# A change to a kernel

A Trainium2 kernel in raw Bass. Each change is traced through the code before it is run; then its result is given, and at the end why.

## The inputs

From the reference program:

~~~python
kernel_name = 'mk_flamingo_gated_d4_seqx_r8_60f9cd'
~~~

The reference program's inputs, by name, type and shape:

~~~text
x: float32 [16, 128, 256]
ctx_1024: float32 [16, 128, 128]
fside_BxSx2_0: float32 [16, 128, 2]
mask_BxS2_bf1: bool [16, 128]
g_xattn: float32 [4]
g_ffn: float32 [4]
L0_xattn_Wq: float32 [256, 256]
L0_xattn_Wkv: float32 [128, 512]
L0_xattn_Wout: float32 [256, 256]
L0_xattn_bout: float32 [256]
L0_ffn_w1: float32 [704, 256]
L0_ffn_w2: float32 [256, 704]
L0_ffn_w3: float32 [704, 256]
L1_xattn_Wq: float32 [256, 2048]
L1_xattn_Wk: float32 [128, 1024]
L1_xattn_Wv: float32 [128, 1024]
L1_xattn_Wo: float32 [2048, 256]
L1_ffn_ln1_w: float32 [256]
L1_ffn_ln2_w: float32 [256]
L1_ffn_Wq: float32 [256, 256]
L1_ffn_Wk: float32 [256, 256]
L1_ffn_Wv: float32 [256, 256]
L1_ffn_Wo: float32 [256, 256]
L1_ffn_A: float32 [256, 16]
L1_ffn_B: float32 [16, 1024]
L1_ffn_W_in_base: float32 [1024, 256]
L1_ffn_W_up_base: float32 [1024, 256]
L1_ffn_W_down: float32 [256, 1024]
L2_xattn_Wq: float32 [256, 2048]
L2_xattn_Wk: float32 [128, 2048]
L2_xattn_Wv: float32 [128, 2048]
L2_xattn_Wo: float32 [2048, 256]
L2_xattn_gq: float32 [128]
L2_xattn_gk: float32 [128]
L2_ffn_w_gate: float32 [1024, 256]
L2_ffn_w_up: float32 [1024, 256]
L2_ffn_w_down: float32 [256, 1024]
L3_xattn_Wq: float32 [256, 256]
L3_xattn_bq: float32 [256]
L3_xattn_Wk: float32 [128, 256]
L3_xattn_bk: float32 [256]
L3_xattn_Wv: float32 [128, 256]
L3_xattn_bv: float32 [256]
L3_xattn_Wkv_dca: float32 [128, 512]
L3_xattn_bkv_dca: float32 [512]
L3_xattn_qn_w: float32 [16]
L3_xattn_qn_b: float32 [16]
L3_xattn_kn_w: float32 [16]
L3_xattn_kn_b: float32 [16]
L3_xattn_kn_dca_w: float32 [16]
L3_xattn_kn_dca_b: float32 [16]
L3_xattn_Wo: float32 [256, 256]
L3_xattn_bo: float32 [256]
L3_ffn_router_w: float32 [256, 8]
L3_ffn_w1: float32 [8, 256, 1024]
L3_ffn_w2: float32 [8, 512, 256]
L3_ffn_w_gate: float32 [256, 1024]
L3_ffn_w_up: float32 [256, 1024]
L3_ffn_w_down: float32 [1024, 256]
~~~

## The kernel

This version passes the check below. Parts that the changes do not touch are left out, as marked.

~~~python
from contextlib import ExitStack
import numpy as np
import concourse.bass as bass
from concourse import mybir
ALU = mybir.AluOpType
ACT = mybir.ActivationFunctionType
F32 = mybir.dt.float32
BF16 = mybir.dt.bfloat16
F32R = mybir.dt.float32r
U8 = mybir.dt.uint8
I32 = mybir.dt.int32
AX = mybir.AxisListType.X
BATCH, TOK, DIM, CDIM = 16, 128, 256, 128
P = 128
KD = DIM // P
GROUP = 4
TURNS = BATCH // GROUP
# ... lines 18 to 31 left out
UNIT = 2 * KD * UH + UH // P * DIM
# ... lines 33 to 47 left out
class Count:
    def __init__(self, sem):
        self.sem, self.base, self.per, self.turns = sem, 1, 0, 0
    def begin(self, per, turns=TURNS):
        self.base += self.per * self.turns
        self.per, self.turns = per, turns
    def at(self, i, n):
        return i * self.per + (self.base + n)
def build(nc, x_in, ctxT_in, ctx_in, pos_in, mrow_in, mcol_in, gates_in, weights, wo_in, modb_in, experts_in, rows_in, rows_out, out):
    with ExitStack() as ctx:
        def sb(name, shape, dt=F32):
            return ctx.enter_context(nc.sbuf_tensor(name, shape, dt))
        def count(name):
            return Count(ctx.enter_context(nc.semaphore(name)))
# ... lines 62 to 72 left out
        MHALF = sb("MHALF", [P, 64])
# ... lines 74 to 79 left out
        HELD = sb("HELD", [P, 1])
        LNM, LNV, LNR = (sb(n, [P, BATCH]) for n in ("LNM", "LNV", "LNR"))
        arenas = ExitStack()
        WREG = [arenas.enter_context(nc.sbuf_tensor(f"WREG{r}", [P, max(WIDTH[r:ROUTED:2])], F32)) for r in range(2)]
        PS = [ctx.enter_context(nc.psum_tensor(f"PS{b}", [P, 512], F32)) for b in range(8)]
# ... lines 85 to 91 stand in the diff
        xn_ready, xnT_ps, xnT_sb = count("xn_ready"), count("xnT_ps"), count("xnT_sb")
        copied = count("copied")
        ctx_loaded = count("ctx_loaded")
        qk_ps, v_ps, qk_pad, qkT_ps, qkT_sb, v_sb = (count(n) for n in ("qk_ps", "v_ps", "qk_pad", "qkT_ps", "qkT_sb", "v_sb"))
        s_ps, s_sub, p_exp, p_norm, pT_ps, pT_sb, av_ps = (count(n) for n in ("s_ps", "s_sub", "p_exp", "p_norm", "pT_ps", "pT_sb", "av_ps"))
        o_tok, oT_ps, oT_sb, out_ps, x_done = (count(n) for n in ("o_tok", "oT_ps", "oT_sb", "out_ps", "x_done"))
        gu_ps, silu_done, h_done, down_ps = (count(n) for n in ("gu_ps", "silu_done", "h_done", "down_ps"))
        sq_done = count("sq_done")
        p_sum = count("p_sum")
        av_sb, avT_ps, qk_read = count("av_sb"), count("avT_ps"), count("qk_read")
# ... lines 102 to 109 left out
        q_ps, qT_sb, q_sums = count("q_ps"), count("qT_sb"), count("q_sums")
        k_ps, k_sq, k_var, k_rstd, k_scaled, kT_ps, kT_sb = (count(n) for n in ("k_ps", "k_sq", "k_var", "k_rstd", "k_scaled", "kT_ps", "kT_sb"))
        ctx_hi, ctx_lo, wk_hi, wk_lo, wq_hi, wq_lo = (count(n) for n in ("ctx_hi", "ctx_lo", "wk_hi", "wk_lo", "wq_hi", "wq_lo"))
        def plain(name):
# ... lines 114 to 125 left out
        STEPS = 256
# ... lines 127 to 129 left out
        class Chain:
# ... lines 131 to 135 left out
            def settle(self):
                self.eng.wait_ge(self.cnt.sem, self.cnt.at(self.i, self.n))
# ... lines 138 to 140 left out
            def close(self):
                self.settle()
                self.eng.sem_inc(self.cnt.sem, STEPS - self.n)
# ... lines 144 to 155 left out
                sp.dma_start(WREG[s % 2][:, a:b], weights[s][:, a:b]).then_inc(w_loaded[s].sem, 16)
        def begin(turns, **per):
            for name, n in per.items():
# ... lines 159 to 165 stand in the diff
                from_here()
            for k in range(n):
                ch.step(dve.bn_stats(LNS[:, k, :], X[:, bass.ds(b + k, 1), :].rearrange("p a d -> p (a d)")))
            ch.settle()
            from_here()
            for k in range(n):
                ch.step(dve.bn_aggr(LNA[:, k, :], LNS[:, k, :]))
            ch.settle()
            dve.tensor_scalar(LNV[:, bass.ds(b, n)], LNA[:, 0:n, 1], 1e-5, None, ALU.add).then_inc(ln_var.sem, 1)
# ... lines 175 to 182 stand in the diff
                     out_ps=out_ps, x_done=x_done, gu_ps=gu_ps, silu_done=silu_done, h_done=h_done,
                     down_ps=down_ps, sq_done=sq_done, gained=gained, zeroed=zeroed, p_sum=p_sum, av_sb=av_sb, avT_ps=avT_ps, qk_read=qk_read, s_max=s_max, m_pad=m_pad, mT_ps=mT_ps, mT_sb=mT_sb,
                     st_ps=st_ps, ctx_loaded=ctx_loaded, q_ps=q_ps, qT_sb=qT_sb, q_sums=q_sums,
# ... lines 186 to 188 left out
        def first_block():
            begin(1, dve_step=STEPS, act_step=STEPS, pool_step=STEPS, p_exp=1, s_sub=1, ln_var=TURNS)
# ... lines 191 to 196 left out
            with nc.Block() as block:
                @block.sync
                def _(sp):
                    sp.dma_start(pos, pos_in).then_inc(inputs_loaded.sem, 16)
                    sp.dma_start(mcol8, mcol_in).then_inc(inputs_loaded.sem, 16)
                    sp.dma_start(gates[:, :], gates_in).then_inc(inputs_loaded.sem, 16)
                    for g in range(TURNS):
                        part = slice(g * GROUP, (g + 1) * GROUP)
                        sp.dma_start(X[:, part, :], x_in[:, part, :]).then_inc(x_loaded[g], 16)
                    load_weights(sp, 0)
# ... lines 207 to 232 left out
                def _(dve):
# ... lines 234 to 248 left out
                    for g in range(TURNS):
                        dve.wait_ge(x_loaded[g], 16)
                        ln_stats(dve, ch, g * GROUP, GROUP)
# ... lines 252 to 254 left out
                def _(act):
                    act.wait_ge(s_sub.sem, s_sub.at(0, 1))
                    nc.scalar.activation(SINCOS[:, :, :, :], ang, ACT.Sin).then_inc(act_step.sem, 1)
# ... lines 258 to 267 stand in the diff
            XQT = XNT[:, 0, :].bitcast(BF16).rearrange("p (k t) -> p k t", k=KD)
            with nc.Block() as block:
                if prefetch is not None:
                    @block.sync
                    def _(sp):
                        load_weights(sp, prefetch)
                if loads is not None:
                    block.sync(loads)
# ... lines 276 to 282 stand in the diff
                        elif kind != "plain":
                            ch.step(ins)
                    if rms:
                        ch.settle()
                        for b in range(BATCH):
                            if b >= 2:
                                dve.wait_ge(dve_step.sem, dve_step.at(0, BATCH + 2 * (b - 1)))
                            ch.step(dve.tensor_tensor_reduce(SQ[:, b % 2, :], XN[:, b, :], XN[:, b, :], 1.0, 0.0,
# ... lines 291 to 294 left out
                        dve.tensor_scalar(var[:, :], aux[:, :], 1.0 / DIM, 1e-6, ALU.mult, ALU.add).then_inc(rstd_in.sem, 1)
                        dve.wait_ge(rstd_out.sem, rstd_out.at(0, 1))
# ... lines 297 to 300 left out
                    if quant:
# ... lines 302 to 307 left out
                        for b in range(BATCH):
                            ch.step(dve.tensor_scalar(XN[:, b, :], XN[:, b, :], rinv[:, b:b + 1], MAGIC, ALU.mult, ALU.add))
                        ch.settle()
                        for g in range(TURNS):
                            part = XN[:, g * GROUP:(g + 1) * GROUP, :]
# ... lines 313 to 319 stand in the diff
                        pool.tensor_tensor(rstd[:, :], var[:, :], MHALF[:, 0:BATCH], ALU.pow).then_inc(rstd_out.sem, 1)
                @block.tensor
                def _(pe):
                    for g in range(TURNS):
                        pe.wait_ge(xn_ready.sem, xn_ready.at(g, 1))
                        for k in range(KD):
                            if g >= 2:
                                pe.wait_ge(xnT_sb.sem, xnT_sb.at(g - 2, k + 1))
                            for b in range(GROUP):
                                ins = pe.transpose(PS[2 * (g % 2) + k][:, b * P:(b + 1) * P],
                                                   XN[:, g * GROUP + b, k * P:(k + 1) * P], IDENT[:, :])
                            ins.then_inc(xnT_ps.sem, 1)
                @block.scalar
                def _(act):
                    dst = XQT if quant else XNT
                    for g in range(TURNS):
                        for k in range(KD):
                            act.wait_ge(xnT_ps.sem, xnT_ps.at(g, k + 1))
                            act.copy(dst[:, k, g * GT:(g + 1) * GT], PS[2 * (g % 2) + k][:, :]).then_inc(xnT_sb.sem, 1)
        def small_attention(s, tg, NH, HD, kind, MODT=None):
            seg, causal = kind == "dca", kind == "causal"
            SL = 4 * HD
            PER = P // SL
            NS = NH // 4
            MR = 3 * HD
            NM = 4 if seg else 2
            V = 64 if seg else 32
            NG = NH * V // 512
            PERG = NS // NG
            segs = ((0, MAIN), (MAIN, TOK)) if seg else ((0, TOK),)
# ... lines 350 to 356 stand in the diff
            else:
                OFF.update(copy_x=-16, project=-13, heads=-12, pads=-7, turn_av=2 * NS + 2, attended=2 * NS + 2,
                           turn_out=2 * NS + 5, out=2 * NS + 6, add=2 * NS + 7, stats=2 * NS + 7)
            LATEST = max(OFF[n] for n in ("add", "mod") if n in OFF)
            LASTP = BATCH - 1 + LATEST // NS
            FIRSTP = OFF["project"] // NS
            LOOP0 = 6
            LOOPS = (BATCH + FIRSTP - LOOP0) // 3
            AVT = PS[5] if NS == 8 else PS[6]
# ... lines 366 to 372 stand in the diff
            with nc.Block() as block:
                xs = tile("xs", [P, 3, KD, TOK])
                cs = None if causal else tile("cs", [P, 3, len(segs), TOK])
# ... lines 376 to 392 left out
                centred = WREG[s % 2][:, 0:(KD + 4) * DIM].rearrange("p (h e) -> p h e", e=HD) if seg else None
                cmean = tile("cmean", [P, (KD + 4) * DIM // HD]) if seg else None
                obias = None if causal else w(s, "bo")
                wq, wo = wk(s, "wq", KD), wk(s, "wo", KD)
                def slot_ops(beta, u):
                    for stage, count_ in STAGES:
                        for n in range(count_):
                            back, at = divmod(OFF[stage] + n, NS)
                            if at == u:
# ... lines 402 to 408 stand in the diff
                    return part[:, :, 0:HD]
                def values_in_psum():
                    if seg:
                        return PS[7][:, :].rearrange("p (a h e) -> p h a e", a=2, h=NH)
                    return PS[7][:, 0:DIM].rearrange("p (h e) -> p h e", h=NH)
                def run(eng, stages, start_of_period=None, end_of_period=None):
# ... lines 415 to 434 left out
                def _(sp):
                    if not causal:
                        sp.wait_ge(pool_step.sem, pool_step.at(0, VINIT))
# ... lines 438 to 455 left out
                def _(pool):
# ... lines 457 to 476 left out
                    def stats(b, n, r):
                        ln_rstd(pool, ln_var.at(b, 1), b, 1)
# ... lines 479 to 483 left out
                def _(pe):
# ... lines 485 to 497 left out
                    def project(b, n, r):
# ... lines 499 to 513 left out
                    def value(b, n, r):
# ... lines 515 to 567 left out
                    def score(b, u, r):
# ... lines 569 to 582 left out
                        for c in range(4):
                            for n in slots:
                                j, half = n % PER, n // PER
                                rows = slice(SL * j, SL * j + MR)
# ... lines 587 to 590 left out
                    def score_t(b, u, r):
# ... lines 592 to 603 left out
                        for c in range(4):
                            for n in (u, u + 1):
                                j, half = n % PER, n // PER
                                rows = slice(SL * j, SL * j + MR + NM)
# ... lines 608 to 649 left out
                    def turn_out(b, n, r):
# ... lines 651 to 684 left out
                def _(dve):
# ... lines 686 to 733 left out
                    chain = [None]
# ... lines 735 to 744 left out
                    def heads(b, n, r):
# ... lines 746 to 781 left out
                    def pads(b, n, r):
# ... lines 783 to 871 left out
                    def stats(b, n, r):
                        ln_stats(dve, chain[0], b, 1, [(x_done, x_done.at(b, 1))])
                    def start_of_period(beta):
                        chain[0] = Chain(dve, dve_step, beta - FIRSTP + seg)
                    def end_of_period(beta):
# ... lines 877 to 879 left out
                def _(act):
                    act.wait_ge(pool_step.sem, pool_step.at(0, VINIT))
                    def heads(b, n, r):
# ... lines 883 to 898 left out
                    def value(b, n, r):
# ... lines 900 to 918 left out
                    def turn_out(b, n, r):
# ... lines 920 to 930 left out
        def folded_attention(s, tg):
            W, STEP = 2, 8
# ... lines 933 to 984 left out
            with nc.Block() as block:
                @block.sync
                def _(sp):
                    sp.dma_start(mraw, mrow_in).then_inc(mask_loaded.sem, 16)
                    for i in range(turns):
                        if i >= 2:
                            sp.wait_ge(s_ps.sem, s_ps.at(i - 2, STEP))
                            sp.wait_ge(copied.sem, copied.at(i - 2, 1))
                        if i:
                            sp.wait_ge(ctx_loaded.sem, ctx_loaded.at(i - 1, 16))
                            sp.wait_ge(raw_loaded[0].sem, raw_loaded[0].at(i - 1, 16))
                        sp.dma_start(CS[:, i % 2, :, :], ctxT_in[:, i * W:(i + 1) * W, :]).then_inc(ctx_loaded.sem, 16)
                        sp.dma_start(CR[:, i % 2, :, :], ctx_in[:, i * W:(i + 1) * W, :]).then_inc(raw_loaded[0].sem, 16)
                        if i == 1:
                            sp.wait_ge(v_ps.sem, v_ps.at(0, UNITS))
                            load_weights(sp, 3)
                @block.gpsimd
                def _(pool):
                    pool.wait_ge(gained.sem, gained.at(0, 1))
                    def x_low(i, n, r):
# ... lines 1005 to 1023 left out
                    def stats(i, n, r):
                        ln_rstd(pool, ln_var.at(i, 1), i * W, W)
                    run(pool, dict(normalise=(normalise, STEP), x_low=(x_low, 1), ctx_mask=(ctx_mask, 1), stats=(stats, 1)))
                @block.tensor
                def _(pe):
# ... lines 1029 to 1100 left out
                    def project_out(i, t, r):
# ... lines 1102 to 1115 left out
                def _(dve):
# ... lines 1117 to 1122 left out
                    chain = [None]
# ... lines 1124 to 1138 left out
                    def probs_low(i, t, r):
# ... lines 1140 to 1159 left out
                    def stats(i, n, r):
                        ln_stats(dve, chain[0], i * W, W, [(x_done, x_done.at(i, 1))])
                    def start_of_period(beta):
                        chain[0] = Chain(dve, dve_step, beta - FIRST)
                    def end_of_period(beta):
# ... lines 1165 to 1169 left out
                def _(act):
# ... lines 1171 to 1174 left out
                    def x_high(i, n, r):
                        if not (isinstance(i, int) and i < 2):
                            act.wait_ge(q_ps.sem, q_ps.at(i - 2, STEP))
                        act.copy(XHI[:, r, :, :], XNT[:, :, bass.ds(i * WT, WT)]).then_inc(x_hi.sem, 1)
                    def queries(i, u, r):
                        part, half = divmod(u, 2)
                        act.wait_ge(q_ps.sem, q_ps.at(i, u + 1))
# ... lines 1182 to 1185 left out
                        act.copy(QT[:, part % 2, 2 * half:2 * half + 2, :].rearrange("p h t -> p (h t)"),
                                 PS[6 + u % 2][:, :]).then_inc(qT_sb.sem, 1)
# ... lines 1188 to 1190 left out
                    def probs_high(i, t, r):
                        act.wait_ge(pT_ps.sem, pT_ps.at(i, t + 1))
                        if t >= 2:
                            act.wait_ge(av_ps.sem, av_ps.at(i, t - 1))
                        elif not (isinstance(i, int) and i == 0):
                            act.wait_ge(av_ps.sem, av_ps.at(i - 1, STEP + t - 1))
                        act.copy(PHI[:, t % 2, :], PS[2][:, :]).then_inc(o_tok.sem, 1)
                    def high(i, t, r):
                        act.wait_ge(av_ps.sem, av_ps.at(i, t + 1))
                        if t >= 2:
                            act.wait_ge(out_ps.sem, out_ps.at(i, t - 1))
                        elif not (isinstance(i, int) and i == 0):
                            act.wait_ge(out_ps.sem, out_ps.at(i - 1, STEP + t - 1))
                        act.copy(UHI[:, t % 2, :], PS[3][:, :]).then_inc(oT_sb.sem, 1)
                    run(act, dict(probs_high=(probs_high, STEP), high=(high, STEP), exponent=(exponent, STEP),
                                  queries=(queries, STEP), x_high=(x_high, 1)))
        def normed_attention(s, tg):
            W, STEP = 2, 8
            turns = BATCH // W
            WT = W * TOK
            UNITS = 8
# ... lines 1212 to 1222 stand in the diff
            LOOP0, LOOPS = 2, (turns - 4) // 2
            wq, wkeys, wvT = w(s, "wq"), w(s, "wk"), w(s, "wvT")
            WO = WREG[1][:, 0:16 * DIM].rearrange("p (h n) -> p h n", h=16)
# ... lines 1226 to 1272 left out
            with nc.Block() as block:
                @block.sync
                def _(sp):
                    for i in range(turns):
                        if i >= 2:
                            sp.wait_ge(ctx_lo.sem, ctx_lo.at(i - 2, 1))
                            sp.wait_ge(copied.sem, copied.at(i - 2, 1))
                        if i:
                            sp.wait_ge(ctx_loaded.sem, ctx_loaded.at(i - 1, 16))
                            sp.wait_ge(raw_loaded[0].sem, raw_loaded[0].at(i - 1, 16))
                        sp.dma_start(CT[:, i % 2, :, :], ctxT_in[:, i * W:(i + 1) * W, :]).then_inc(ctx_loaded.sem, 16)
                        sp.dma_start(CR[:, i % 2, :, :], ctx_in[:, i * W:(i + 1) * W, :]).then_inc(raw_loaded[0].sem, 16)
                        if i == 1:
                            sp.wait_ge(v_ps.sem, v_ps.at(0, UNITS))
                            load_weights(sp, 5)
                @block.gpsimd
                def _(pool):
# ... lines 1290 to 1293 left out
                    def x_low(i, n, r):
# ... lines 1295 to 1297 left out
                    def ctx_low(i, n, r):
# ... lines 1299 to 1301 left out
                    def rows_low(i, n, r):
# ... lines 1303 to 1305 left out
                    def query_rstd(i, u, r):
                        if not (isinstance(i, int) and i == 0):
                            pool.wait_ge(p_exp.sem, p_exp.at(i - 1, u // 2 * 2 + 2))
                        pool.wait_ge(rstd_in.sem, rstd_in.at(i, u + 1))
                        pool.tensor_tensor(qrstd[:, u, :], qvar[:, u, :], MHALF[:, 0:4], ALU.pow).then_inc(rstd_out.sem, 1)
                    def key_rstd(i, t, r):
                        pool.wait_ge(k_var.sem, k_var.at(i, t + 1))
                        pool.tensor_tensor(krstd[:, t % 2, :], kvar[:, t % 2, :], MHALF[:, 0:4], ALU.pow).then_inc(k_rstd.sem, 1)
                    def normalise(i, t, r):
                        pool.wait_ge(p_sum.sem, p_sum.at(i, t + 1))
# ... lines 1316 to 1325 stand in the diff
                    pe.wait_ge(wo_loaded[1].sem, 16)
                    for n in range(UNITS):
# ... lines 1328 to 1334 left out
                    def queries(i, u, r):
# ... lines 1336 to 1345 left out
                        ins.then_inc(q_ps.sem, 1)
# ... lines 1347 to 1397 left out
                    def project_out(i, t, r):
# ... lines 1399 to 1409 left out
                    run(pe, dict(scores=(scores, STEP), turn_keys=(turn_keys, STEP), values=(values, STEP), queries=(queries, STEP),
                                 keys=(keys, STEP), turn_probs=(turn_probs, STEP), query_sums=(query_sums, STEP),
                                 project_out=(project_out, STEP)))
                @block.vector
                def _(dve):
# ... lines 1415 to 1421 left out
                    chain = [None]
                    def query_var(i, u, r):
# ... lines 1424 to 1428 left out
                    def key_sums(i, t, r):
# ... lines 1430 to 1451 left out
                    def probs_low(i, t, r):
                        dve.wait_ge(o_tok.sem, o_tok.at(i, t + 1))
                        earlier(dve, av_ps, i, t, 2)
                        dve.tensor_tensor(PLO[:, t % 2, :], PS[2][:, :], PHI[:, t % 2, :].bitcast(F32),
                                          ALU.subtract).then_inc(pT_sb.sem, 1)
                    def low(i, t, r):
                        dve.wait_ge(oT_sb.sem, oT_sb.at(i, t + 1))
                        earlier(dve, out_ps, i, t, 2)
                        dve.tensor_tensor(ULO[:, t % 2, :], PS[3][:, :], UHI[:, t % 2, :].bitcast(F32),
                                          ALU.subtract).then_inc(av_sb.sem, 1)
                    def add(i, n, r):
                        dve.wait_ge(out_ps.sem, out_ps.at(i, STEP))
# ... lines 1464 to 1477 stand in the diff
                    for n in range(UNITS):
                        act.copy(part_of(WQH, n), part_of(wq, n)).then_inc(wq_hi.sem, 1)
# ... lines 1480 to 1483 left out
                    def x_high(i, n, r):
                        if not (isinstance(i, int) and i < 2):
                            act.wait_ge(q_ps.sem, q_ps.at(i - 2, STEP))
                        act.copy(XHI[:, r, :, :], XNT[:, :, bass.ds(i * WT, WT)]).then_inc(x_hi.sem, 1)
# ... lines 1488 to 1492 left out
                    def rows_high(i, n, r):
                        act.wait_ge(raw_loaded[0].sem, raw_loaded[0].at(i, 16))
                        if not (isinstance(i, int) and i < 2):
                            act.wait_ge(av_ps.sem, av_ps.at(i - 2, STEP))
                        act.copy(CRH[:, r, :, :], CR[:, r, :, :]).then_inc(xn_ready.sem, 1)
                    def queries(i, u, r):
                        part, half = divmod(u, 2)
                        act.wait_ge(q_ps.sem, q_ps.at(i, u + 1))
# ... lines 1501 to 1504 left out
                        act.activation(QT[:, part % 2, 2 * half:2 * half + 2, :].rearrange("p h t -> p (h t)"), PS[5][:, :],
                                       ACT.Copy, scale=w(s, "gq")).then_inc(qT_sb.sem, 1)
# ... lines 1507 to 1537 left out
        def ffn_block(s, kind, pairs, tg=None, MODT=None):
# ... lines 1539 to 1582 left out
            with nc.Block() as block:
                if mod:
                    @block.sync
                    def _(sp):
                        sp.dma_start(modb[:, :], modb_in).then_inc(modb_loaded.sem, 16)
                if moe:
                    @block.sync
                    def _(sp):
                        with sp.Fori(1, pairs) as q:
                            for a in range(2):
                                sp.wait_ge(w_lo.sem, w_lo.at(0, 4 * q + (2 * a - 2)))
                                sp.dma_start(raw[a], experts_in[:, bass.ds(2 * q + (a - 2), 1), :].rearrange("p a n -> p (a n)"))\
                                    .then_inc(raw_loaded[a].sem, 16)
# ... lines 1596 to 1675 left out
                def _(pool):
# ... lines 1677 to 1681 left out
                    def x_low(count_, t):
# ... lines 1683 to 1690 left out
                    def stats(q, n):
                        t, f = divmod(n, NF)
                        if f == NF - 1 and t > TURNS:
                            ln_rstd(pool, ln_var.at(q, t - TURNS), (t - TURNS - 1) * GROUP, GROUP)
# ... lines 1695 to 1698 left out
                def _(dve):
# ... lines 1700 to 1722 left out
                    def combine(ch, q, t):
                        a, g = divmod(t, TURNS)
                        dve.wait_ge(down_ps.sem, down_ps.at(q, NF * (t + 1)))
                        dve.wait_ge(x_done.sem, x_done.at(q, t))
# ... lines 1727 to 1735 left out
                        ins.then_inc(x_done.sem, 1)
                    def stats(ch, q, t):
                        ln_stats(dve, ch, (t - TURNS) * GROUP, GROUP, [(x_done, x_done.at(q, t + 1))])
                    def pair(q):
                        ch = Chain(dve, dve_step, q)
                        if moe:
                            dve.wait_ge(x_done.sem, x_done.at(q, 0))
# ... lines 1743 to 1745 left out
                        for n in range(T * NF):
# ... lines 1747 to 1749 left out
                            if n % NF == NF - 1 and n // NF > TURNS:
                                stats(ch, q, n // NF - 1)
                        combine(ch, q, T - 1)
                        stats(ch, q, T - 1)
                        ch.close()
# ... lines 1755 to 1761 stand in the diff
            XS = tile("XS", [P, KD, GT])
            w1 = WB[:, 0:KD * HID0].rearrange("p (k n) -> p k n", k=KD)
# ... lines 1764 to 1780 left out
            with nc.Block() as block:
                @block.sync
                def _(sp):
                    sp.dma_start(rows_in.rearrange("(n p) d -> p n d", p=P), ZERO[:, :].unsqueeze(1).broadcast_to([P, SLOTS, DIM]))\
                        .then_inc(rows_cleared, 16)
                @block.gpsimd
                def _(pool):
# ... lines 1788 to 1795 stand in the diff
                    pe.matmul(PS[7][:, 0:3], ONES[:, :], wsum, start=True, stop=True).then_inc(s_sub.sem, 1)
                    pe.wait_ge(gained.sem, gained.at(0, 1))
# ... lines 1798 to 1807 left out
                    def turn_hidden(i, b):
                        pe.wait_ge(o_tok.sem, o_tok.at(i, b + 1))
                        pe.wait_ge(pT_sb.sem, pT_sb.at(i, b))
                        for c in range(NCH):
                            ins = pe.transpose(PSB[6][:, c * P:(c + 1) * P], HQ[:, b % 2, c * P:(c + 1) * P], IDENTB[:, :])
                        ins.then_inc(pT_ps.sem, 1)
                    def project_down(i, b):
                        pe.wait_ge(pT_sb.sem, pT_sb.at(i, b + 1))
                        pe.wait_ge(x_done.sem, x_done.at(i, b))
# ... lines 1817 to 1819 left out
                        ins.then_inc(down_ps.sem, 1)
# ... lines 1821 to 1848 left out
                def _(dve):
# ... lines 1850 to 1869 left out
                    def hidden(ch, i, b):
# ... lines 1871 to 1886 left out
                        ch.settle()
                        ch.link(dve.tensor_scalar(Y, H, hinv, MAGIC, ALU.mult, ALU.add))
                        ch.link(dve.tensor_scalar(Y, Y, MAGIC + 127.0, MAGIC - 128.0, ALU.min, ALU.max))
                        if b >= 2:
                            dve.wait_ge(pT_ps.sem, pT_ps.at(i, b - 1))
                        dve.tensor_scalar(HQ[:, b % 2, 0:HID0], Y, MAGIC, None, ALU.subtract).then_inc(o_tok.sem, 1)
                    def add_out(i, b):
                        dve.wait_ge(down_ps.sem, down_ps.at(i, b + 1))
# ... lines 1895 to 1915 stand in the diff
            WT = weights[s]
            at_unit = [KD * EXPERTS + SLOTS, KD * EXPERTS + SLOTS + UNIT]
# ... lines 1918 to 1920 left out
            XN_SLOT, RAW_SLOT = EXPERTS - 3, EXPERTS - 1
            late = ExitStack()
            scope[0], scope[1] = late, "routed"
            EXP = tile("EXP", [P, EXPERTS * UNIT])
# ... lines 1925 to 1929 left out
            XN = EXP[:, XN_SLOT * UNIT:XN_SLOT * UNIT + BATCH * DIM].rearrange("p (b d) -> p b d", d=DIM)
# ... lines 1931 to 1933 left out
            def early_loads(sp):
# ... lines 1935 to 2039 left out
                    def _(sp):
                        sp.wait_ge(unit_lo, 2)
                        load_expert(sp, RAW_SLOT)
                        sp.wait_ge(scattered, 16 * TOPK * BATCH)
                        for e in range(XN_SLOT, RAW_SLOT):
                            load_expert(sp, e)
                    @block.tensor
                    def _(pe):
                        pe.wait_ge(table_loaded, 16)
                        for b in range(BATCH):
                            for k in range(KD):
                                ins = pe.matmul(PS[6][:, b * EXPERTS:(b + 1) * EXPERTS], XNT[:, k, b * TOK:(b + 1) * TOK],
                                                router[:, k, :], start=(k == 0), stop=(k == KD - 1))
                        ins.then_inc(logits_ps, 1)
                        pe.wait_ge(chosen, 1)
                        rank = PS[7][:, 0:BE].rearrange("p (b e) -> p b e", e=EXPERTS)
                        pe.matmul(rank, EARLIER[:, :], both, start=True, stop=False, skip_group_check=True)
                        for d in range(1, BATCH):
                            pe.matmul(rank[:, d:BATCH, :], ONES[:, :], both[:, 0:BATCH - d, :], start=False,
                                      stop=(d == BATCH - 1), skip_group_check=True)
                        pe.matmul(PS[7][:, 256:256 + EXPERTS], ONES[:, :], perx, start=True, stop=True,
                                  skip_group_check=True).then_inc(rank_ps, 1)
                        pe.wait_ge(unit_lo, 2)
                        unit_steps(pe, X2, H2)
                    @block.scalar
                    def _(act):
                        act.wait_ge(unit_loaded[0], 16)
                        act.copy(WHI[:, 0:HALF], raw[:, 0:HALF]).then_inc(unit_hi, 1)
                        unit_x_high(act, X2, 0)
                        act.copy(WHI[:, HALF:UNIT], raw[:, HALF:UNIT]).then_inc(unit_hi, 1)
                        act.wait_ge(quant_step.sem, 5)
                        act.activation(ex, ex, ACT.Exp).then_inc(p_exp.sem, 1)
                        unit_x_high(act, X2, 1)
                        for n in range(STEPS_U):
                            unit_silu(act, H, n)
                            if n % NF == 1 and 0 < n // NF < TURNS - 1:
                                unit_x_high(act, X2, n // NF + 1)
# ... lines 2077 to 2261 left out
                    def _(pool):
                        for j in range(2):
                            pool.wait_ge(unit_hi, j + 3)
                            cols = slice(j * HALF, (j + 1) * HALF)
                            pool.tensor_tensor(WLO[:, cols], RAW[:, cols], WHI[:, cols].bitcast(F32), ALU.subtract).then_inc(unit_lo, 1)
# ... lines 2267 to 2295 left out
            def back_block():
# ... lines 2297 to 2299 left out
                with nc.Block() as block:
                    @block.sync
                    def _(sp):
                        for g in range(TURNS):
                            sp.wait_ge(group_done, g + 1)
                            part = slice(g * GROUP, (g + 1) * GROUP)
                            sp.dma_start(out[:, part, :], X[:, part, :]).then_inc(stored.sem, 16)
                        sp.wait_ge(stored.sem, 16 * TURNS)
                    @block.tensor
                    def _(pe):
                        pe.wait_ge(unit_lo, 4)
                        unit_steps(pe, X2, H2)
                    @block.scalar
                    def _(act):
                        for t in range(2):
                            unit_x_high(act, X2, t)
                        for n in range(STEPS_U):
                            unit_silu(act, H, n)
                            if n % NF == 1 and 0 < n // NF < TURNS - 1:
                                unit_x_high(act, X2, n // NF + 1)
                    @block.gpsimd
                    def _(pool):
                        for t in range(2):
                            unit_x_low(pool, X2, t)
                        for r in range(3):
                            pool.wait_ge(row_stored[r], 16 * (SLOTS // 3))
                        for b in range(BATCH):
                            for k in range(TOPK):
                                j = TOPK * b + k
                                pool.indirect_dma_start(back[:, j, :], None, rows_out,
                                                        bass.IndirectOffsetOnAxis(ap=WHERE[:, j:j + 1], axis=0))\
                                    .then_inc(gathered[b // GROUP], 16)
                            if b in (3, 9):
                                unit_x_low(pool, X2, 2 + b // 9)
                    @block.vector
                    def _(dve):
# ... lines 2336 to 2342 left out
                        for n in range(STEPS_U):
# ... lines 2344 to 2346 left out
                            if n >= 4:
                                lo, hi = (n - 4) * TOPK * BATCH // 12, (n - 3) * TOPK * BATCH // 12
                                ch.settle()
                                dve.wait_ge(x_done.sem, x_done.at(0, (n - 2) // NF))
# ... lines 2351 to 2354 left out
                                if n % NF == 2 and n > NF:
                                    ch.settle()
                                    dve.sem_inc(group_done, 1)
                        unit_combine(dve, ch, TURNS - 1)
# ... lines 2359 to 2365 stand in the diff
                    part()
            late.close()
# ... lines 2368 to 2377 left out
        def load_wo(layer):
            def load(sp):
                sp.dma_start(WREG[1][:, 0:16 * DIM], wo_in[layer]).then_inc(wo_loaded[layer].sem, 16)
            return load
        program = [
            lambda: norm_block(1),
# ... lines 2384 to 2397 stand in the diff
        ]
        for n, part in enumerate(program):
# ... lines 2400 to 2406 left out
def rows(m):
# ... lines 2408 to 2417 left out
    for at in (0, 32, 64):
# ... lines 2419 to 2431 left out
def lay_out(i):
# ... lines 2433 to 2440 left out
    heads = lambda n: everywhere(np.tile(c(f"L3_xattn_{n}"), 16))
# ... lines 2442 to 2492 left out
~~~

## The check

Each version is built for the chip and then run in the instruction-level simulator with its race detector on. The run must end, and the outputs must be finite and agree with the reference within bounds. A version can fail by a data race, a semaphore race, a deadlock, NaN or inf, wrong values, a read of memory that it has not written, or a refusal by the build. The simulator fills memory that was never written with NaN and refuses most reads of bytes that still belong to an earlier tile.

## Change 1, to the kernel above

~~~diff
--- before.py
+++ after.py
@@ -85,7 +85,7 @@
         PSB = [b[:, :].bitcast(BF16) for b in PS]
         w_loaded = [count(f"w_loaded{s}") for s in range(len(LAYOUT))]
         inputs_loaded = count("inputs_loaded")
-        ln_var = count("ln_var")
+        ln_var, ln_power = count("ln_var"), count("ln_power")
         stored = count("stored")
         dve_step, act_step, pool_step = count("dve_step"), count("act_step"), count("pool_step")
         rstd_in, rstd_out = count("rstd_in"), count("rstd_out")
@@ -159,7 +159,8 @@
                 named[name].begin(n, turns)
         def ln_stats(dve, ch, b, n, mine=()):
             def from_here():
-                dve.memset(HELD[:, :], 0.0)
+                if not isinstance(b, int):
+                    dve.memset(HELD[:, :], 0.0)
             for cnt, at in mine:
                 dve.wait_ge(cnt.sem, at)
             if mine:
@@ -175,8 +176,8 @@
             ch.step(dve.tensor_copy(LNM[:, bass.ds(b, n)], LNA[:, 0:n, 0]))
         def ln_rstd(pool, at, b, n):
             pool.wait_ge(ln_var.sem, at)
-            pool.tensor_tensor(LNR[:, bass.ds(b, n)], LNV[:, bass.ds(b, n)], MHALF[:, 0:n], ALU.pow)
-        named = dict(ln_var=ln_var, dve_step=dve_step, act_step=act_step, pool_step=pool_step, rstd_in=rstd_in, rstd_out=rstd_out,
+            return pool.tensor_tensor(LNR[:, bass.ds(b, n)], LNV[:, bass.ds(b, n)], MHALF[:, 0:n], ALU.pow)
+        named = dict(ln_var=ln_var, ln_power=ln_power, dve_step=dve_step, act_step=act_step, pool_step=pool_step, rstd_in=rstd_in, rstd_out=rstd_out,
                      xn_ready=xn_ready, xnT_ps=xnT_ps, xnT_sb=xnT_sb, copied=copied, qk_ps=qk_ps, v_ps=v_ps,
                      qk_pad=qk_pad, qkT_ps=qkT_ps, qkT_sb=qkT_sb, v_sb=v_sb, s_ps=s_ps, s_sub=s_sub, p_exp=p_exp,
                      p_norm=p_norm, pT_ps=pT_ps, pT_sb=pT_sb, av_ps=av_ps, o_tok=o_tok, oT_ps=oT_ps, oT_sb=oT_sb,
@@ -258,10 +259,10 @@
                     nc.scalar.activation(TG[:, :], gates[:, :], ACT.Tanh).then_inc(p_exp.sem, 1)
                     act.wait_ge(p_exp.sem, p_exp.at(0, 1))
                     act.sem_inc(act_step.sem, STEPS - 1)
-        def norm_block(prefetch, kind="plain", tg=None, rows=None, loads=None):
+        def norm_block(prefetch, kind="plain", tg=None, rows=None, loads=None, stats=False):
             rms, quant = kind == "rms", kind == "quant"
             begin(TURNS, xn_ready=1, xnT_ps=KD, xnT_sb=KD)
-            begin(1, dve_step=STEPS, rstd_in=int(rms), rstd_out=int(rms))
+            begin(1, dve_step=STEPS, rstd_in=int(rms), rstd_out=int(rms), ln_var=TURNS * stats, ln_power=TURNS * stats)
             XN = tile("xn", [P, BATCH, DIM]) if rows is None else rows
             SQ = tile("sq", [P, 2, DIM]) if rms else None
             var, rstd, aux, rinv = (tile(n, [P, BATCH]) for n in ("var", "rstd", "aux", "rinv"))
@@ -276,7 +277,13 @@
                 @block.vector
                 def _(dve):
                     ch = Chain(dve, dve_step)
+                    if stats:
+                        ln_stats(dve, ch, 0, GROUP)
                     for b in range(BATCH):
+                        if stats and b % GROUP == 0:
+                            if b + GROUP < BATCH:
+                                ln_stats(dve, ch, b + GROUP, GROUP)
+                            dve.wait_ge(ln_power.sem, ln_power.at(0, b // GROUP + 1))
                         ins = dve.tensor_scalar(XN[:, b, :], X[:, b, :], LNM[:, b:b + 1], LNR[:, b:b + 1], ALU.subtract, ALU.mult)
                         if kind == "plain" and b % GROUP == GROUP - 1:
                             ins.then_inc(xn_ready.sem, 1)
@@ -313,7 +320,12 @@
                             ch.link(dve.tensor_scalar(part, part, MAGIC + 127.0, MAGIC - 128.0, ALU.min, ALU.max))
                             dve.tensor_scalar(part, part, MAGIC, None, ALU.subtract).then_inc(xn_ready.sem, 1)
                     ch.close()
-                if rms:
+                if stats:
+                    @block.gpsimd
+                    def _(pool):
+                        for g in range(TURNS):
+                            ln_rstd(pool, ln_var.at(0, g + 1), g * GROUP, GROUP).then_inc(ln_power.sem, 1)
+                elif rms:
                     @block.gpsimd
                     def _(pool):
                         pool.wait_ge(rstd_in.sem, rstd_in.at(0, 1))
@@ -350,7 +362,7 @@
             OFF = dict(turn=-4, value=-1, score=0, pad_max=NS - 2, turn_max=NS, score_t=NS + 1, av=NS + 3)
             if seg:
                 OFF.update(copy_x=-12, project=-9, heads=-8, rstd=-8, pads=-6, turn_av=3 * NS + 1, attended=3 * NS + 1,
-                           turn_out=4 * NS, out=4 * NS + 1, add=4 * NS + 2, stats=4 * NS + 2)
+                           turn_out=4 * NS, out=4 * NS + 1, add=4 * NS + 2)
             elif causal:
                 OFF.update(copy_x=-12, project=-10, heads=-9, pads=-7, turn_av=3 * NS + 1, attended=3 * NS + 1,
                            turn_out=4 * NS, out=4 * NS + 1, add=4 * NS + 2, mod=4 * NS + 3)
@@ -366,7 +378,7 @@
             begin(BATCH, copied=1, ctx_loaded=0 if causal else 16 * len(segs), qk_ps=1, qk_read=1, v_ps=1, qk_pad=1, qkT_ps=4,
                   qkT_sb=4, v_sb=1, s_ps=NS, s_max=NS, m_pad=1, mT_ps=2, mT_sb=2, st_ps=NS, p_exp=NS, av_ps=NS,
                   av_sb=NG, avT_ps=NG, o_tok=NG, oT_ps=1, oT_sb=1, out_ps=1, x_done=1, rstd_in=int(seg), rstd_out=2 * seg, sq_done=int(seg),
-                  q_ps=int(causal), qT_sb=int(causal), ln_var=int(not causal))
+                  q_ps=int(causal), qT_sb=int(causal), ln_var=int(kind == "rope"))
             begin(LASTP - FIRSTP + 1 + seg, dve_step=STEPS)
             VINIT = 2
             begin(1, pool_step=VINIT if causal else VINIT + 1, zeroed=1, gained=1)
@@ -402,7 +414,7 @@
                                 yield stage, back, n
                 STAGES = [("attended", NG), ("add", 1), ("turn_max", 2), ("score", NS), ("turn_av", NG), ("rstd", 2 * seg),
                           ("copy_x", 1), ("score_t", NS), ("av", NS), ("pad_max", 1), ("turn", 4), ("turn_out", 1), ("out", 1), ("mod", int(causal)),
-                          ("project", 1), ("value", 1), ("heads", 2), ("pads", 1 + seg), ("stats", int(not causal))]
+                          ("project", 1), ("value", 1), ("heads", 2), ("pads", 1 + seg), ("stats", int(kind == "rope"))]
                 def features(part):
                     if seg:
                         return part.rearrange("p h (a v) -> p h a v", a=2)[:, :, :, 0:HD]
@@ -1212,11 +1224,11 @@
             OFF = dict(x_high=-6, x_low=-5, ctx_high=-4, ctx_low=-3, queries=0, squares=0, keys=0, key_squares=0, key_sums=0,
                        key_rstd=0, query_sums=1, query_var=1, query_rstd=1, scale_keys=1, turn_keys=2, keys_out=2, scores=3,
                        subtract=3, exponent=3, sums=4, normalise=4, turn_probs=4, probs_high=4, probs_low=4, rows_high=-4, rows_low=-3, values=5, high=5, low=5,
-                       project_out=6, add=14, stats=14)
+                       project_out=6, add=14)
             begin(turns, x_hi=1, x_lo=1, ctx_loaded=16, raw_loaded0=16, ctx_hi=1, ctx_lo=1, q_ps=STEP, qT_sb=STEP, sq_done=STEP,
                   q_sums=STEP, rstd_in=STEP, rstd_out=STEP, k_ps=STEP, k_sq=STEP, k_var=STEP, k_rstd=STEP, k_scaled=STEP,
                   kT_ps=STEP, kT_sb=STEP, s_ps=STEP, s_sub=STEP, p_exp=STEP, p_sum=STEP, p_norm=STEP, pT_ps=STEP, o_tok=STEP, pT_sb=STEP, copied=1, xn_ready=1,
-                  av_ps=STEP, oT_sb=STEP, av_sb=STEP, out_ps=STEP, x_done=1, ln_var=1)
+                  av_ps=STEP, oT_sb=STEP, av_sb=STEP, out_ps=STEP, x_done=1)
             begin(1, v_ps=UNITS, w_hi=UNITS, w_lo=UNITS, wk_hi=4, wk_lo=4, wq_hi=8, wq_lo=8)
             begin(turns + 2, dve_step=STEPS)
             FIRST, LAST = -1, turns - 1 + OFF["add"] // STEP
@@ -1316,10 +1328,8 @@
                         pr = PR[:, t % 2, :].rearrange("p (h c) -> p h c", h=4)
                         pool.tensor_tensor(pr, pr, psums[:, t % 2, :].unsqueeze(2).broadcast_to([P, 4, P]),
                                            ALU.mult).then_inc(p_norm.sem, 1)
-                    def stats(i, n, r):
-                        ln_rstd(pool, ln_var.at(i, 1), i * W, W)
                     run(pool, dict(normalise=(normalise, STEP), query_rstd=(query_rstd, STEP), key_rstd=(key_rstd, STEP),
-                                   x_low=(x_low, 1), ctx_low=(ctx_low, 1), rows_low=(rows_low, 1), stats=(stats, 1)))
+                                   x_low=(x_low, 1), ctx_low=(ctx_low, 1), rows_low=(rows_low, 1)))
                 @block.tensor
                 def _(pe):
                     pe.wait_ge(w_loaded[s].sem, 32)
@@ -1464,14 +1474,12 @@
                         xb = X[:, bass.ds(i * W, W), :].rearrange("p a d -> p (a d)")
                         dve.scalar_tensor_tensor(out=xb, in0=PS[4][:, :], scalar=TG[:, tg:tg + 1], in1=xb,
                                                  op0=ALU.mult, op1=ALU.add).then_inc(x_done.sem, 1)
-                    def stats(i, n, r):
-                        ln_stats(dve, chain[0], i * W, W, [(x_done, x_done.at(i, 1))])
                     def start_of_period(beta):
                         chain[0] = Chain(dve, dve_step, beta - FIRST)
                     def end_of_period(beta):
                         chain[0].close()
                     run(dve, dict(add=(add, 1), sums=(sums, STEP), subtract=(subtract, STEP), low=(low, STEP), scale_keys=(scale_keys, STEP),
-                                  query_var=(query_var, STEP), key_sums=(key_sums, STEP), probs_low=(probs_low, STEP), stats=(stats, 1)), start_of_period, end_of_period)
+                                  query_var=(query_var, STEP), key_sums=(key_sums, STEP), probs_low=(probs_low, STEP)), start_of_period, end_of_period)
                 @block.scalar
                 def _(act):
                     act.wait_ge(w_loaded[s].sem, 32)
@@ -1755,7 +1763,7 @@
                     all_pairs(dve, pair)
         def quant_block(s, tg):
             begin(TURNS, dve_step=STEPS, act_step=STEPS, copied=1, gu_ps=GROUP, silu_done=GROUP, h_done=GROUP,
-                  o_tok=GROUP, pT_ps=GROUP, pT_sb=GROUP, down_ps=GROUP, x_done=GROUP, rstd_in=1, ln_var=GROUP)
+                  o_tok=GROUP, pT_ps=GROUP, pT_sb=GROUP, down_ps=GROUP, x_done=GROUP, rstd_in=1)
             begin(1, s_ps=1, s_sub=1, gained=1, p_exp=1)
             NCH = HID0P // P
             WB = tile("WB", [P, WIDTH[s]], BF16)
@@ -1788,8 +1796,6 @@
                     with pool.Fori(0, TURNS) as i:
                         pool.wait_ge(gu_ps.sem, gu_ps.at(i, 0))
                         pool.tensor_copy(XSB[:, :, :], XQT[:, :, bass.ds(i * GT, GT)]).then_inc(copied.sem, 1)
-                        for b in range(GROUP):
-                            ln_rstd(pool, ln_var.at(i, b + 1), i * GROUP + b, 1)
                 @block.tensor
                 def _(pe):
                     pe.wait_ge(s_ps.sem, s_ps.at(0, 1))
@@ -1895,21 +1901,15 @@
                         xb = X[:, bass.ds(i * GROUP + b, 1), :].rearrange("p a d -> p (a d)")
                         dve.scalar_tensor_tensor(out=xb, in0=PS[7][:, 0:DIM], scalar=hout[:, b % 2:b % 2 + 1], in1=xb,
                                                  op0=ALU.mult, op1=ALU.add).then_inc(x_done.sem, 1)
-                    def stats(ch, i, b):
-                        ln_stats(dve, ch, i * GROUP + b, 1, [(x_done, x_done.at(i, b + 1))])
                     with dve.Fori(0, TURNS) as i:
                         ch = Chain(dve, dve_step, i)
                         ch.step(dve.tensor_scalar(cu, AQ[:, bass.ds(i * GROUP, GROUP)], wmean[:, 1:2], None, ALU.mult))
                         dve.tensor_scalar(cg, AQ[:, bass.ds(i * GROUP, GROUP)], wmean[:, 0:1], None, ALU.mult).then_inc(rstd_in.sem, 1)
                         for b in range(GROUP):
                             hidden(ch, i, b)
-                            if b >= 2:
-                                stats(ch, i, b - 2)
                             if b:
                                 add_out(i, b - 1)
                         add_out(i, GROUP - 1)
-                        for b in (GROUP - 2, GROUP - 1):
-                            stats(ch, i, b)
                         ch.close()
                     dve.sem_inc(p_exp.sem, 1)
         def routed_tail(s, tg):
@@ -2359,7 +2359,7 @@
                         dve.wait_ge(x_done.sem, x_done.at(0, TURNS))
                         dve.sem_inc(group_done, 1)
                         ch.close()
-            norm_block(None, rows=XN, loads=early_loads)
+            norm_block(None, rows=XN, loads=early_loads, stats=True)
             for n, part in enumerate((front_block, slots_block, back_block)):
                 with ExitStack() as area:
                     scope[0], scope[1] = area, f"routed{n}"
@@ -2384,14 +2384,14 @@
             lambda: small_attention(0, 0, 32, 8, "rope"),
             lambda: norm_block(2, "quant"),
             lambda: quant_block(1, 4),
-            lambda: norm_block(None, loads=load_wo(0)),
+            lambda: norm_block(None, loads=load_wo(0), stats=True),
             lambda: folded_attention(2, 1),
             lambda: norm_block(4, "rms", 5),
             lambda: small_attention(3, None, 16, 16, "causal", MODT=modulation(True)),
             lambda: ffn_block(3, "mod", 1, 5, MODT=modulation(False)),
             lambda: norm_block(None, loads=load_wo(1)),
             lambda: normed_attention(4, 2),
-            lambda: norm_block(6),
+            lambda: norm_block(6, stats=True),
             lambda: ffn_block(5, "plain", 1, 6),
             lambda: norm_block(None),
             lambda: small_attention(6, 3, 16, 16, "dca"),
~~~

### Trace

1. The hunks in order.
 - A new counter `ln_power`.
 - `from_here` in `ln_stats` skips the `HELD` memset when `b` is an int.
 - `ln_rstd` returns its instruction, and `named` gains `ln_power`.
 - `norm_block` gains `stats`, with `ln_var=TURNS * stats, ln_power=TURNS * stats` under `begin(1, ...)`.
 - Its vector body computes statistics by groups (X, LNS, LNA, LNV, LNM) and waits on `ln_power`. Its gpsimd body computes LNR.
 - `small_attention` of kind "dca" loses `stats` in `OFF`, `ln_var` and `STAGES`.
 - `normed_attention` loses `stats` on Pool and Vector, and its `ln_var`.
 - `quant_block` loses its `ln_rstd` loop, its stats and its `ln_var`.
 - Three norm blocks get `stats=True`: after `quant_block`, after `normed_attention`, and in `routed_tail`.

2. Does each removed producer have a replacement before LNM and LNR are read? `quant_block(1, 4)` is followed by `norm_block(None, loads=load_wo(0), stats=True)`. `normed_attention(4, 2)` is followed by `norm_block(6, stats=True)`. The "dca" attention is the last printed part before the omitted end of the program, and the tail calls `norm_block(None, rows=XN, loads=early_loads, stats=True)`. The rope, folded and ffn blocks keep their stats. All three norms have kind "plain", so the new `if stats: ... elif rms:` never drops a needed rms Pool body. Coverage closes.

3. Does the "dca" scheduler look up a missing `OFF["stats"]`? `for n in range(count_)` is empty with `int(kind == "rope")` equal to 0, and the lookup is inside it. The same form serves `("rstd", 2 * seg)`, whose key the causal update lacks. `LATEST` takes only "add" and "mod", so the period count does not move. In `normed_attention` both dict entries go together with the key, and `LAST` uses `OFF["add"]`. Its `run` body is left out.

4. Counter arithmetic. `at(i, n)` is `i * per + base + n`, and `begin` first adds the old `per * turns`. In a stats norm, `ln_var` has per 4 and turns 1. Pool waits for `at(0, 1)` to `at(0, 4)`, and the four `ln_stats` calls give four increments. In the quant part `ln_var` is no longer begun; the preceding `norm_block(2, "quant")` sets per 0 after folding in the rope block's 16, so the base stays exact. `ln_power` advances by 4 in each stats norm and by 0 in others.
 Base 1 means that a semaphore must start at 1. `p_exp.at(0, 1)` is 2 and is met after one printed tanh increment, so an omitted line raises it. Whether that line runs over `named` is not printed; `ln_power` is entered there as the others are.

5. Deadlock test of the new cross wait. DVE does `ln_stats(0)`, then at `b = 0` does `ln_stats(4)`, then waits for `ln_power` 1. Pool needs only `ln_var` 1 for that, which is already given. At `b = 4`, `ln_stats(8)` precedes the wait for 2. At `b = 8`, `ln_stats(12)` precedes the wait for 3. At `b = 12`, the wait for 4 needs `ln_var` 4, given at `b = 8`. No cycle.
 Steps on `dve_step` are 4 × (4 + 4 + 1) = 36 of 256, and `ch.close()` fills the rest.

6. Operands. LNV is fp32 in SBUF, and the Pool pow is the form used before. `ln_rstd` waits on `ln_var`, raised by the instruction that writes LNV, and its own completion raises `ln_power`. DVE waits on that before it reads LNR. The LNR path closes at `.then_inc(ln_power.sem, 1)`.

7. Does dropping the `HELD` memset unorder anything? It writes only `HELD`. Where `mine` exists, the waits on `x_done` remain before `bn_stats`; the `ch.settle()` between `bn_stats` and `bn_aggr` remains too. No semaphore rode on the memset. It carries no printed dependency.

8. Reuse of LNS and LNA between groups. `ln_stats(4)` rewrites LNS after the previous call settled its `bn_aggr`. Its `bn_aggr` rewrites LNA after a settle whose count includes the earlier `tensor_copy` of LNM. The shape of LNS is omitted, but `first_block` uses the same `n = 4` with the same call.

9. LNM is written on DVE by `ch.step(dve.tensor_copy(LNM[:, bass.ds(b, n)], ...))`, the last line of `ln_stats`, and is read on DVE by the normalising `tensor_scalar`. Is the write waited for? `step` does not settle by itself: `ln_stats` follows its runs of `step` with explicit `ch.settle()`. The Trainium skill's VectorE page states that DRAIN does not make a same-engine read-after-write safe and that a stale per-partition scalar is read without a semaphore.
 - Columns 0 to 3: the copy is step 9. `ln_stats(4)` at `b = 0` settles at step 13 and later, so the copy is covered.
 - Columns 4 to 7: the copy is step 18. `ln_stats(8)` at `b = 4` settles beyond it.
 - Columns 8 to 11: the copy is step 27. `ln_stats(12)` at `b = 8` settles beyond it.
 - Columns 12 to 15: the copy is step 36, issued at `b = 8`. At `b = 12`, `if b + GROUP < BATCH` is 16 < 16, false, so no `ln_stats` and no settle run.

10. Does the wait on `ln_power.at(0, 4)` cover step 36? Pool's fourth pow waits for `ln_var` 4. That increment is on `dve.tensor_scalar(LNV...)`, issued before the `tensor_copy`. Its completion says nothing of the later copy. Between the copy and the read come the `ln_power` 3 wait, four normalising instructions for `b = 8..11`, whose only increment is `xn_ready`, and the `ln_power` 4 wait. DVE never waits on `xn_ready`. The next wait on `dve_step` is in `ch.close()`, after `b = 15`. So the reads of `LNM[:, 12:13]` to `LNM[:, 15:16]` have no semaphore path from their writer.

11. Could four intervening DVE instructions excuse it? The same skill page measured one intervening DVE instruction removing the staleness, so values on silicon would probably be right. That is timing and not an order by semaphore. The kernel waits even across intervening instructions: in the rms body `SQ[:, b % 2, :]` is rewritten only after `dve.wait_ge(dve_step.sem, dve_step.at(0, BATCH + 2 * (b - 1)))`. That speaks for a detector that wants an explicit wait. Previously the LNM reads were in a later block than the writes.

12. Remaining places. `xn` writes and PE reads keep `xn_ready` at each fourth `b`. X is only read in the norm block, alongside the statistics. The `early_loads` body is omitted.

13. Ranking: the one concrete fault is the last group's LNM, written at `b = 8` and read at `b = 12..15` without a settle. It is present on every schedule in the first stats norm, after `quant_block`. Everything else closes apart from the unseen initial value of `ln_power`. The forecast is a data race on LNM, with some chance that the detector accepts the intervening instructions.

Verdict before the run: it fails with a data race (chance of passing: 25 in 100).

### Result

The version failed with a data race.

~~~text
RaceCondition: Single-core race (core 0)
READ(LNM) without proper synchronization with prior op WRITE(LNM) which is DVE instruction #995, but this READ is only synchronized with DVE instructions through #994.
Prior Instruction I-5807 : DVE TensorCopy out=[dt.float32@LNM_set+12:[[16, 128], [1, 4]]] in=[dt.float32@LNA_set:[[8, 128], [2, 4]]]  update:S[dve_step]++1
Current Instruction I-5814 : DVE TensorScalarPtr wait:S[ln_power]>=5 out=[dt.float32@xn_5_set+3072:[[4096, 128], [1, 256]]] in=[dt.float32@X_set+3072:[[4096, 128], [1, 256]], dt.float32@LNM_set+12:[[16, 128], [1, 1]], dt.float32@LNR_set+12:[[16, 128], [1, 1]]] op0=AluOpType.subtract reverse0=False op1=AluOpType.mult reverse1=False apply_transpose=False is_tensor_scalar_addr=False is_scalar_tensor_tensor=False is_tensor_tensor_scan=False negate_second_output=False 
~~~

## Trying a fix

Step 9 found this fault and step 10 closed off the other path. The message's WRITE, #995, is the `LNM_set+12` copy. The READ at `LNM_set+12` waits for `ln_power` at 5, which is `ln_power.at(0, 4)` with base 1, and that reaches only #994, the `LNV` write.

~~~diff
--- before.py
+++ after.py
@@ -284,4 +284,6 @@
                             if b + GROUP < BATCH:
                                 ln_stats(dve, ch, b + GROUP, GROUP)
+                            else:
+                                ch.settle()
                             dve.wait_ge(ln_power.sem, ln_power.at(0, b // GROUP + 1))
                         ins = dve.tensor_scalar(XN[:, b, :], X[:, b, :], LNM[:, b:b + 1], LNR[:, b:b + 1], ALU.subtract, ALU.mult)
~~~

At `b = 12` the new `ch.settle()` waits for all 36 steps, the last being the `LNM` copy, so the four remaining reads are ordered. It adds no increment and waits only on DVE instructions already issued, so neither the counts nor the progress change. All three stats norms share the line. The risk is a later fault that this one hid, in the ffn statistics without the `HELD` memset or in the attention blocks that lost theirs. Chance of passing: 82 in 100.

The patched version passed the check.

The pass confirms that a settle at `b = 12` orders the last `LNM` reads, and that no later fault shows in that run. It does not prove on its own each removed statistics hunk, and the patched version was not run on a chip. The patch cures the fault: the wait reaches the copy itself and keeps the whole change. It gives up only DVE's freedom to start the last four reads before that copy completes.

## Why change 1 failed

The rule comes from the message: a read on DVE needs a wait or an explicit drain that covers the earlier DVE write. The Trainium skill's VectorE page also says that DRAIN alone does not make this safe. Before the change the statistics of these norms were written in an earlier block. The printed chains of `quant_block` and `normed_attention` end in `close()`, and that settles before it fills the count; the end of the "dca" chain is left out.

On a chip, that page measured one intervening DVE instruction as enough to remove the staleness. Here four normalising instructions intervene, so likely only the checker objects (not run on a chip).

The trace in hindsight. Steps 9 and 10 decided it, and both hold. The message settles the doubt of step 11: the detector does not accept intervening instructions as order. The pass of the patched version settles step 4's doubt about the unseen initial value of `ln_power`, and shows no harm from the removed statistics of steps 2 and 3 in that run. Steps 3 and 4 leaned on left-out lines and said so. No second fault was named, and none showed.

To carry over. When a loop prefetches its next group and each prefetch call's inner waits cover the previous call's last write, trace the last trip, where no further call is made. A semaphore raised by the instruction before a write does not cover that write.
